# Rebalancing the two halves of each item's edge tiles (14/13 to 15/12) in the second GNN layer, with the PE's start-up wait adapted

A Trainium2 kernel in raw Bass, reviewed for correctness before it was run.

## The reference

~~~python
import numpy as np
import jax
import jax.numpy as jnp
def _softmax(x, axis=-1):
    return jax.nn.softmax(x, axis=axis)
def _gelu(x):
    return jax.nn.gelu(x, approximate=True)
def _silu(x):
    return jax.nn.silu(x)
def _sigmoid(x):
    return jax.nn.sigmoid(x)
def _layernorm(x, axis=-1, eps=1e-05):
    m = jnp.mean(x, axis=axis, keepdims=True)
    v = jnp.var(x, axis=axis, keepdims=True)
    return (x - m) / jnp.sqrt(v + eps)
def _scatter_add(tgt, idx, src, axis=0):
    return tgt.at[idx].add(src)
def _segment_sum(src, seg, n):
    return jax.ops.segment_sum(src, seg, n)
kernel_name = 'mk_gnn_preln_d2_gnn_r8_4fd009'
def setup_inputs(seed: int=0):
    np.random.seed(seed)
    _w = jnp.asarray
    def _rec_inputs():
        import jax
        import jax.numpy as jnp
        _gk = jax.random.key(seed)
        x = -0.0002117 + 1 * jax.random.normal(jax.random.fold_in(_gk, 1), (1250, 512), jnp.float32)
        _s = jax.random.randint(jax.random.fold_in(_gk, 2), (20000,), 0, 1250, jnp.int32)
        _d = jax.random.randint(jax.random.fold_in(_gk, 3), (20000,), 0, 1250, jnp.int32)
        _loop = jnp.arange(1250, dtype=jnp.int32)
        src = jnp.concatenate([_s, _d, _loop])
        dst = jnp.concatenate([_d, _s, _loop])
        _o = jnp.argsort(dst, stable=True)
        src = src[_o]
        dst = dst[_o]
        edge_attr_512 = -8.16379e-05 + 0.999858 * jax.random.normal(jax.random.fold_in(_gk, 12), (41250, 512), jnp.float32)
        return (x, src, dst, edge_attr_512)
    x, src, dst, edge_attr_512 = _rec_inputs()
    def _L0_gnn_setup():
        import jax, jax.numpy as jnp
        import numpy as np
        N_NODES = 6250
        N_EDGES = 50000
        IN_DIM = 512
        OUT_DIM = 512
        key = jax.random.key(seed)
        k1, k2, k3, k4 = jax.random.split(key, 4)
        x = jax.random.normal(k1, (N_NODES, IN_DIM), dtype=jnp.float32)
        edge_index = jax.random.randint(k2, (2, N_EDGES), 0, N_NODES, dtype=jnp.int64)
        W = jax.random.normal(k3, (OUT_DIM, IN_DIM), dtype=jnp.float32) / np.sqrt(IN_DIM)
        b = jax.random.normal(k4, (OUT_DIM,), dtype=jnp.float32) * 0.01
        return {'x': x, 'edge_index': edge_index, 'W': W, 'b': b}
    _L0_gnn_all = _L0_gnn_setup()
    _L0_gnn_in = {k: v for k, v in _L0_gnn_all.items() if k in ('W', 'b')}
    del _L0_gnn_all
    def _L1_gnn_setup():
        import jax, jax.numpy as jnp
        import numpy as np
        N_NODES = 2500
        N_EDGES = 25000
        N_SEG = 16
        EXTENT = 32
        N_PATHS = 64
        OP_SIZE = N_SEG * EXTENT
        key = jax.random.key(seed)
        k1, k2, k3, k4, k5, k6 = jax.random.split(key, 6)
        x_nodes = jax.random.normal(k1, (N_NODES, OP_SIZE), dtype=jnp.float32)
        x_edges = jax.random.normal(k2, (N_EDGES, OP_SIZE), dtype=jnp.float32)
        path_coeffs = jax.random.normal(k3, (N_PATHS,), dtype=jnp.float32)
        src = jax.random.randint(k4, (N_EDGES,), 0, N_NODES, dtype=jnp.int64)
        dst = jax.random.randint(k5, (N_EDGES,), 0, N_NODES, dtype=jnp.int64)
        path_indices = jax.random.randint(k6, (N_PATHS, 3), 0, N_SEG, dtype=jnp.int64)
        return {'x_nodes': x_nodes, 'x_edges': x_edges, 'path_coeffs': path_coeffs, 'src': src, 'dst': dst, 'path_indices': path_indices}
    _L1_gnn_all = _L1_gnn_setup()
    _L1_gnn_in = {k: v for k, v in _L1_gnn_all.items() if k in ('path_coeffs', 'path_indices')}
    del _L1_gnn_all
    return {'x': x, 'src': src, 'dst': dst, 'edge_attr_512': edge_attr_512, 'L0_gnn_W': _L0_gnn_in['W'], 'L0_gnn_b': _L0_gnn_in['b'], 'L1_gnn_path_coeffs': _L1_gnn_in['path_coeffs'], 'L1_gnn_path_indices': _L1_gnn_in['path_indices']}
def reference(x, src, dst, edge_attr_512, L0_gnn_W, L0_gnn_b, L1_gnn_path_coeffs, L1_gnn_path_indices):
    import jax
    import jax.numpy as jnp
    def _L0_gnn_ref(x, edge_index, W, b):
        import jax, jax.numpy as jnp
        import numpy as np
        N_NODES = 6250
        N_EDGES = 50000
        IN_DIM = 512
        OUT_DIM = 512
        n = x.shape[0]
        loops = jnp.arange(n, dtype=edge_index.dtype)
        row = jnp.concatenate([edge_index[0], loops])
        col = jnp.concatenate([edge_index[1], loops])
        deg = jax.ops.segment_sum(jnp.ones(row.shape[0], dtype=x.dtype), row, num_segments=n)
        dis = jax.lax.rsqrt(deg)
        norm = dis[row] * dis[col]
        h = x @ W.T + b
        out = jax.ops.segment_sum(norm[:, None] * h[row], col, num_segments=n)
        return jax.nn.relu(out)
    def _L1_gnn_ref(x_nodes, x_edges, path_coeffs, src, dst, path_indices):
        import jax, jax.numpy as jnp
        import numpy as np
        N_NODES = 2500
        N_EDGES = 25000
        N_SEG = 16
        EXTENT = 32
        N_PATHS = 64
        OP_SIZE = N_SEG * EXTENT
        n_nodes = x_nodes.shape[0]
        x1 = x_nodes[src].reshape(-1, N_SEG, EXTENT)
        x2 = x_edges.reshape(-1, N_SEG, EXTENT)
        i1, i2, i3 = (path_indices[:, 0], path_indices[:, 1], path_indices[:, 2])
        contrib = path_coeffs[None, :, None] * x1[:, i1, :] * x2[:, i2, :]
        edge_out = jnp.zeros((x2.shape[0], N_SEG, EXTENT), x_nodes.dtype).at[:, i3, :].add(contrib)
        out = jnp.zeros((n_nodes, OP_SIZE), x_nodes.dtype).at[dst].add(edge_out.reshape(-1, OP_SIZE))
        return out
    edge_index = jnp.stack([src, dst])
    h = jnp.maximum(_layernorm(x, axis=-1), 0.0)
    x = x + _L0_gnn_ref(h, edge_index, L0_gnn_W, L0_gnn_b)
    h = jnp.maximum(_layernorm(x, axis=-1), 0.0)
    x = x + _L1_gnn_ref(h, edge_attr_512, L1_gnn_path_coeffs, src, dst, L1_gnn_path_indices)
    return x
_drawn_inputs = setup_inputs
def setup_inputs(seed=0):
    import zlib
    import numpy as np
    out = dict(_drawn_inputs(seed))
    spreads = {}
    factors = {'L0_gnn_b': 7.841}
    for name, (base, spread) in spreads.items():
        noise = np.random.default_rng([zlib.crc32(name.encode()), seed]).standard_normal(out[name].shape)
        drawn = base * np.exp(spread * noise) if base else spread * noise
        out[name] = jnp.asarray(drawn.astype(out[name].dtype))
    for name, factor in factors.items():
        out[name] = (out[name] * factor).astype(out[name].dtype)
    return out
~~~

## The kernel before

This version passed the check below.

Parts that the change does not touch are left out, as marked.

~~~python
import concourse.bass as bass
from concourse import mybir
from contextlib import ExitStack
from itertools import count
def gnn_layers_kernel(nc, x, src, dst, edge_attr, W, bias, coeffs, paths, out):
    fp32, bf16, fp16 = mybir.dt.float32, mybir.dt.bfloat16, mybir.dt.float16
    i32, u32 = mybir.dt.int32, mybir.dt.uint32
    ALU, ACT, AX = mybir.AluOpType, mybir.ActivationFunctionType, mybir.AxisListType
    ds = bass.ds
    P = 128
    N, D = x.shape
    E = edge_attr.shape[0]
    NP = coeffs.shape[0]
    U = 32
    EPS = 1e-5
    C = -(-N // P)
    assert C % 2 == 0
    LAST = N - (C - 1) * P
    K = D // P
    S4 = 4
    M = P // S4
    NORMAL, LAST_ITEM = [7, 7, 7, 6], [7, 7, 6, 6]
    CUT = [[(0, 4), (0, 4), (0, 3), (0, 3)], [(4, 7), (4, 7), (3, 7), (3, 6)]]
    CUT_LAST = [[(0, 4), (0, 4), (0, 3), (0, 3)], [(4, 7), (4, 7), (3, 6), (3, 6)]]
    T = max(NORMAL)
    TI = sum(NORMAL)
    TB = sum(b - a for a, b in CUT[0])
    FULL = E // (P * TI)
    ITEMS = FULL + 1
    SIDES = S4 * ITEMS
    SF = S4 * FULL
    LAST_EDGE = FULL * P * TI
    TAIL = (E - LAST_EDGE) % P
    TR = LAST_ITEM[-1] - 1
    AT_LAST = FULL * TI
    AT_REST = AT_LAST + sum(LAST_ITEM[:-1])
    COLS = AT_REST + TR + 1
    assert (E - LAST_EDGE) // P + 1 == sum(LAST_ITEM) and TAIL > 0
    WINDOWS = N // M + 2
    PLACES = N // P + 2
    TOP = N + 2 * M - P
    FAR, STARTS, SPREADS, TURNS = SIDES, SIDES + ITEMS, SIDES + 2 * ITEMS, SIDES + 3 * ITEMS
    KEPT = SIDES + 4 * ITEMS
    G = 4
    PG = NP // G
    LATE = 14
    SURE = NP - LATE
    EDGE = 10
    assert SURE > (G - 1) * PG
    TURN = 2 * G
    MIX_AT, MIX_LAST = {1: [G - 1], 0: [G - 2], G: [0], 2 * G - 1: [1]}, {1: [G - 1], 0: [G - 2], G: [0], G + 2: [1]}
    MIX_END = [G - 2, G - 1]
    RING = 2 * T
    ROWS_A = 5
    LATER = 4
    DEG_A = 6
    CW = C * P
    AW = CW + M
    KW = C * M
    AWAY = 4096
    EXACT = 256
    EARLY = 3
    PARTS = 3
    AHEAD = 4
    NOWHERE = 8192
    BANK = 512
    SEGS = D // U
    FIELDS = [3, 3, 2]
    WORDS = [-(-NP // 3), -(-NP // 3), PG // 2]
    PAUSES = [PG // 4, 3 * PG // 4]
    def offsets(sizes):
        at = [0]
        for n in sizes:
            at.append(at[-1] + n)
        return at
    SIDE_AT, LAST_AT = offsets(NORMAL), offsets(LAST_ITEM)
    def by_partition(edges):
        items = edges[0:LAST_EDGE].rearrange("(i r) -> i r", r=P * TI)
        views = [items[:, P * SIDE_AT[s]:P * SIDE_AT[s + 1]].rearrange("i (p t) -> p i t", t=n) for s, n in enumerate(NORMAL)]
        for s, n in enumerate(LAST_ITEM[:-1] + [TR]):
            first = LAST_EDGE + P * LAST_AT[s]
            views.append(edges[first:first + P * n].rearrange("(p t) -> p t", t=n))
        return views + [edges[E - TAIL:E].rearrange("(p t) -> p t", t=1)]
    def side_columns(mem, s):
        return mem[:, 0:AT_LAST].rearrange("p (i c) -> p i c", c=TI)[:, :, SIDE_AT[s]:SIDE_AT[s + 1]]
    def last_columns(mem, s):
        return mem[:, AT_LAST + LAST_AT[s]:AT_LAST + LAST_AT[s + 1]]
    def by_column(mem):
        views = [side_columns(mem, s) for s in range(S4)] + [last_columns(mem, s) for s in range(S4 - 1)]
        return views + [mem[:, AT_REST:AT_REST + TR], mem[0:TAIL, AT_REST + TR:COLS]]
    def by_item(mem):
        return mem[:, 0:SF].rearrange("p (i s) -> p i s", s=S4)
    edge_items = edge_attr[0:LAST_EDGE, :].rearrange("(i r) d -> i r d", r=P * TI)
    edge_full = [edge_items[:, P * SIDE_AT[s]:P * SIDE_AT[s + 1], :].rearrange("i (p t) d -> p i (t d)", t=n)
                 for s, n in enumerate(NORMAL)]
    edge_last = []
    for s, n in enumerate(LAST_ITEM[:-1] + [TR]):
        first = LAST_EDGE + P * LAST_AT[s]
        edge_last.append(edge_attr[first:first + P * n, :].rearrange("(p t) d -> p (t d)", t=n))
    edge_tail = edge_attr[E - TAIL:E, :]
    h2_dram = nc.dram_tensor("h2_rows", (N, D), fp32).ap()
    def tiles_before(cut):
        return offsets([b - a for a, b in cut])
    ctx = ExitStack()
    with ctx:
        def sb(name, shape, dt):
            return ctx.enter_context(nc.sbuf_tensor(name, shape, dt))
        def sem(name):
            return ctx.enter_context(nc.semaphore(name))
        x1_mem = sb("x1_mem", [P, S4 * T * D], fp32)
        x2_mem = sb("x2_mem", [P, S4 * T * D], fp32)
        q_mem = sb("q_mem", [P, 2 * TB * PG * U], fp32)
        hot_mem = sb("hot_mem", [P, S4 * T * M], fp32)
        x1 = x1_mem[:, :].rearrange("p (t d) -> p t d", d=D)
        x2 = x2_mem[:, :].rearrange("p (t d) -> p t d", d=D)
        x1_segs, x2_segs = (mem[:, :].rearrange("p (t n u) -> p t n u", n=SEGS, u=U) for mem in (x1_mem, x2_mem))
        q = [q_mem[:, s * TB * PG * U:(s + 1) * TB * PG * U].rearrange("p (t n u) -> p t n u", n=PG, u=U)
             for s in range(2)]
        hot = hot_mem[:, :].rearrange("p (t n) -> p t n", n=M)
        class Carve:
            def __init__(self, mem):
                self.mem, self.at = mem, 0
            def take(self, words):
                self.at += words
                return self.mem[:, self.at - words:self.at]
        in_x2, in_x1, in_q = Carve(x2_mem), Carve(x1_mem), Carve(q_mem)
        w_rows = in_x2.take(K * D).rearrange("p (k n) -> p k n", k=K)
        wT = in_x2.take(K * D).rearrange("p (k n) -> p k n", k=K)
        h1 = in_x2.take(D)
        h1T = in_x2.take(D)
        key_hot = in_x2.take(RING * KW // 2).bitcast(bf16).rearrange("p (r n) -> p r n", r=RING)
        iota_h = in_x2.take(KW // 2).bitcast(fp16)
        row_hot = [hot_mem[:, s * T * P // 2:(s + 1) * T * P // 2].bitcast(bf16).rearrange("p (t n) -> p t n", n=P)
                   for s in range(2)]
        in_agg, in_hot = Carve(x2_mem), Carve(hot_mem)
        in_agg.take(sum(b - a for a, b in CUT[0][0:EARLY]) * D)
        counts_b = in_agg.take(C * CW // 2).bitcast(bf16).rearrange("p (c n) -> p c n", c=C)
        hw = in_x1.take((C + 1) * D).rearrange("p (c n) -> p c n", c=C + 1)
        xs = in_x1.take(C * D).rearrange("p (c n) -> p c n", c=C)
        y = in_x1.take(2 * D).rearrange("p (s n) -> p s n", s=2)
        h2 = in_x1.take(2 * D).rearrange("p (s n) -> p s n", s=2)
        rests = [y[:, 0, :], y[:, 1, :], h2[:, 0, :], h2[:, 1, :]]
        in_idx = Carve(in_x1.take(3 * COLS))
        src_i = in_idx.take(COLS).bitcast(i32)
        src_f = in_idx.take(COLS)
        dst_f = in_idx.take(COLS)
        stats = in_x1.take(C * 6).rearrange("p (c n) -> p c n", c=C)
        mv = in_x1.take(C * 2).rearrange("p (c n) -> p c n", c=C)
        rstd = in_x1.take(C)
        shift = in_x1.take(C)
        deg = in_x1.take(C)
        dis = in_x1.take(C)
        deg_max = in_x1.take(1)
        deg_max_all = in_x1.take(1)
        deg_max_i = in_x1.take(1).bitcast(i32)
        stats2 = in_x1.take(6)
        mv2 = in_x1.take(2)
        rs2 = in_x1.take(2 * 2).rearrange("p (s n) -> p s n", s=2)
        countsT = in_q.take(C * AW).rearrange("p (c n) -> p c n", c=C)
        dst_i = in_q.take(COLS).bitcast(i32)
        first_row = in_q.take(P)
        iota_i = in_x2.take(CW).bitcast(i32)
        spare = Carve(sb("spare", [P, 2740], fp32)[:, :])
        bias_b = spare.take(D)
        src_chunk = spare.take(COLS)
        minus_row = spare.take(COLS)
        src_row = spare.take(COLS)
        tmp_c = spare.take(COLS)
        keys = spare.take(TI)
        in_window = spare.take(TI)
        clamped = spare.take(TI)
        keys_next = spare.take(TI)
        span = spare.take(2 * SIDES)
        span_all = spare.take(2 * SIDES)
        after_counts = Carve(spare.mem)
        after_counts.take(D)
        laid = after_counts.take(5 * NP).rearrange("p (k n) -> p k n", k=5)
        laid_sum = after_counts.take(5 * NP).rearrange("p (k n) -> p k n", k=5)
        running = [after_counts.take(2 * NP) for i in range(2)]
        path_rows = after_counts.take(NP * 3).rearrange("p (n c) -> p n c", c=3)
        after_counts.at = max(after_counts.at, spare.at)
        path_rows_i = after_counts.take(NP * 3).bitcast(i32)
        path_cols_i = after_counts.take(3).bitcast(i32)
        path_vals = after_counts.take(5)
        places = after_counts.take(2)
        path_cols = after_counts.take(3)
        kept = after_counts.take(1)
        partition = after_counts.take(1)
        key_col = after_counts.take(1)
        number = laid[:, 0, :]
        key_row = laid[:, 1, :]
        same = laid[:, 2, :]
        before = laid[:, 3, :]
        first = laid[:, 4, :]
        repeats = laid_sum[:, 0, :]
        merged = laid_sum[:, 1, :]
        place_rows = laid_sum[:, 2:4, :]
        spread = laid_sum[:, 4, :]
        codes = running[0]
        ident = sb("ident", [P, P], fp32)[:, :]
        dst_rel = sb("dst_rel", [P, COLS], fp32)[:, :]
        src_cols = sb("src_cols", [P, COLS], i32)[:, :]
        src_now = sb("src_now", [P, TI], i32)
        iota_f = sb("iota_f", [P, M], fp32)
        shift_w = sb("shift_w", [P, WINDOWS], fp32)
        base_f = sb("base_f", [P, SIDES], fp32)
        meta = sb("meta", [P, KEPT + 1], i32)
        n_kept = meta[0:1, KEPT:KEPT + 1]
        iota_p = sb("iota_p", [P, P], fp32)
        place = sb("place", [P, P], fp32)
        row_of = sb("row_of", [P, ITEMS], fp32)
        over = sb("over", [P, ITEMS], fp32)
        pos = sb("pos", [P, 1], fp32)
        place_tmp = sb("place_tmp", [P, 5], fp32)
        lane = sb("lane", [P, 1], fp32)
        lane_i = sb("lane_i", [P, 1], i32)
        item_f = sb("item_f", [P, 3 * ITEMS], fp32)
        item_i = sb("item_i", [P, 3 * ITEMS], i32)
        pause = sb("pause", [P, 2 * TURN * (M // 2)], fp32)
        coef = sb("coef", [P, NP], fp32)
        packed = sb("packed", [1, sum(WORDS)], i32)
        zeros_b = sb("zeros_b", [1, BANK], bf16)
        rel = sb("rel", [P, 2, TI], fp32)
        S = sb("S", [P, NP * U], fp32)
# ... lines 225 to 233 left out
        psum = ctx.enter_context(nc.psum_tensor("psum", [P, 8 * BANK], fp32))
        ps = [psum[:, i * BANK:(i + 1) * BANK] for i in range(8)]
        key_sums = [psum[:, s * BANK:s * BANK + KW] for s in range(2)]
        MIX = 4
# ... lines 238 to 255 left out
        xs_stored = sem("xs_stored")
        x1_in = [[sem(f"x1_in{j}_{i}") for i in range(2)] for j in range(2)]
        x2_in = [sem(f"x2_in{j}") for j in range(2)]
        x1_last = [[sem(f"x1_last{j}_{i}") for i in range(2)] for j in range(2)]
# ... lines 260 to 324 left out
        def _(sp):
# ... lines 326 to 336 left out
            def load(item, turn):
                for j in range(2):
                    at = tiles_before(CUT[j])
                    sp.wait_ge(multiplied, group_before(turn, j * G + G - 1))
                    if j:
                        wait_rows(sp, x1_in[0], turn, TB)
                    for s in range(S4):
                        if j == 0 and s == EARLY:
                            sp.wait_ge(agg_summed, C)
                        a, b = CUT[j][s]
                        to = x2_mem[:, (j * TB + at[s]) * D:(j * TB + at[s + 1]) * D]
                        sp.dma_start(to, edge_full[s][:, ds(item, 1), a * D:b * D].rearrange("p b n -> p (b n)")
                                     ).then_inc(x2_in[j], 16)
            def load_last(again, turn):
                for j in range(2):
                    at = tiles_before(CUT_LAST[j])
                    sp.wait_ge(multiplied, group_before(turn, j * G + G - 1))
                    if j:
                        wait_rows(sp, x1_last[0], again, tiles_before(CUT_LAST[0])[-1])
                    for s in range(S4):
                        a, b = CUT_LAST[j][s]
                        first = j * TB + at[s]
                        n = min(b, TR if s == S4 - 1 else b) - a
                        sp.dma_start(x2_mem[:, first * D:(first + n) * D], edge_last[s][:, a * D:(a + n) * D]).then_inc(x2_last[j], 16)
# ... lines 361 to 380 left out
        def _(pool):
# ... lines 382 to 538 left out
            def gather(j, tiles, landed):
                for t in tiles:
                    now = src_now[:, j * TB + t:j * TB + t + 1].bitcast(u32)
                    pool.indirect_dma_start(x1[:, j * TB + t, :], None, h2_dram[:, :],
                                            bass.IndirectOffsetOnAxis(ap=now, axis=0)).then_inc(landed, 16)
            def gather_turn(item, n_place, start, turn, cuts, landed):
                col = item * TI
                for j in range(2):
                    n = tiles_before(cuts[j])[-1]
                    pool.wait_ge(multiplied, group_before(turn, j * G))
                    pool.sem_inc(pool_steps, 1)
                    nc.gpsimd.tensor_copy(src_now[:, j * TB:j * TB + n], src_cols[:, ds(col, n)]).then_inc(idx_copied, 1)
                    col = col + n
                    pool.wait_ge(idx_copied, turn * 2 + j + 1)
# ... lines 553 to 562 left out
            with pool.Fori(0, ITEMS - 1) as item:
                gather_item(item, CUT, x1_in)
            gather_item(ITEMS - 1, CUT_LAST, x1_last)
            total = pool.snap(**all_placed(turn_count))
            pool.wait_ge(out_added, total * 16 + 16)
        @block.vector
        def _(dve):
# ... lines 570 to 600 left out
            last_item = [ap[:, AT_LAST:COLS].rearrange("p (i c) -> p i c", i=1) for ap in (src_cols, src_i)]
            for (to, cols), cuts, sizes in ((full_items, CUT, NORMAL), (last_item, CUT_LAST, LAST_ITEM)):
                first, n = offsets(sizes), 0
                for cut in cuts:
# ... lines 605 to 770 left out
            def product_turn(again, turn, next_item):
                for j in range(2):
                    n = tiles_before(CUT[j])[-1]
                    wait_rows(dve, x1_in[j], turn, n)
                    dve.wait_ge(x2_in[j], turn * (16 * S4) + 16 * S4)
                    for g in range(G):
                        product_slot(turn, j * G + g, g, j * TB, n)
                        if j and g == 0:
                            many_next = item_turn_count(next_item)
                return many_next
            def product_last(again, turn):
                for j in range(2):
                    n = tiles_before(CUT_LAST[j])[-1]
                    wait_rows(dve, x1_last[j], again, n)
                    dve.wait_ge(x2_last[j], again * (16 * (S4 + j)) + 16 * (S4 + j))
                    for g in range(G):
                        product_slot(turn, j * G + g, g, j * TB, n)
            def item_turn_count(item):
                return dve.value_load(meta[0:1, TURNS + item:TURNS + item + 1], min_val=1, max_val=WINDOWS * PLACES)
# ... lines 790 to 805 left out
        def _(act):
# ... lines 807 to 859 left out
            save_features(C)
            total = act.snap(**all_turns(turn_count))
            act.wait_ge(counts_added, total * S4 + 2)
            for c in range(DEG_A):
                nc.scalar.activation(counts_b[:, c, :], countsT[:, c, 0:CW], ACT.Copy, accum_out=deg[:, c:c + 1]).then_inc(degrees_ready, 1)
            act.wait_ge(var_ready, 2)
            nc.scalar.activation(dis, dis, ACT.Sqrt).then_inc(root_ready, 1)
            for c in range(C + 1):
                if c < C:
                    act.wait_ge(g_ready, 3 + c)
                    nc.scalar.activation(parts[0][c], hw[:, c + 1, :], ACT.Copy).then_inc(parts_in[0], 1)
                m = c - 1
                if m >= 0:
                    act.wait_ge(rest_ready, m + 1)
                    nc.scalar.activation(parts[1][m], rests[m % 4], ACT.Copy).then_inc(parts_in[1], 1)
            act.wait_ge(parts_in[2], C)
            for c in range(C):
                rows = P if c < C - 1 else LAST
                act.wait_ge(agg_summed, c + 1)
                nc.scalar.activation(y[:, c % 2, :], ps[agg_bank(c)], ACT.Relu, scale=dis[:, c:c + 1]).then_inc(y_ready, 1)
                act.wait_ge(var_ready, c + 3)
                nc.scalar.activation(rs2[:, c % 2, 0:1], rs2[:, c % 2, 0:1], ACT.Sqrt).then_inc(root_ready, 1)
                act.wait_ge(xs_ready, 5 * c + 5)
                if c >= 2:
                    act.wait_ge(h2_stored[c % 2], 16 * (c // 2))
                nc.scalar.activation(h2[:, c % 2, :], xs[:, c, :], ACT.Relu, bias=rs2[:, c % 2, 1:2],
                                     scale=rs2[:, c % 2, 0:1]).then_inc(h2_ready, 1)
                act.dma_start(out[c * P:c * P + rows, :], xs[0:rows, c, :]).then_inc(xs_stored, 16)
                act.wait_ge(h2_ready, c + 1)
                act.dma_start(h2_dram[c * P:c * P + rows, :], h2[0:rows, c % 2, :]).then_inc(h2_stored[c % 2], 16)
            act.wait_ge(paths_ready, 1)
            slots = [act.alloc_register(f"slots_{n}") for n in range(WORDS[2])]
            act.load(slots, packed[0:1, WORDS[0] + WORDS[1]:sum(WORDS)])
            act.sem_inc(a_chain1, 4)
            act.wait_ge(items_ready, 2)
            turn_count = counter(act, "act_turn1")
            def place_sums(item, window, n, turn):
                v, late, shift_by, away = (place_tmp[:, i:i + 1] for i in range(4))
                def chain(step):
                    act.wait_ge(p_chain, turn * 6 + step)
                    act.sem_inc(scalar_steps, 1)
                nc.scalar.activation(v, row_of[:, ds(item, 1)], ACT.Identity, bias=shift_w[:, ds(window, 1)])
                nc.scalar.activation(shift_by, shift_w[:, ds(n * (P // M), 1)], ACT.Relu, bias=over[:, ds(item, 1)]).then_inc(p_chain, 1)
                chain(1)
                nc.scalar.activation(late, shift_w[:, ds(n * (P // M), 1)], ACT.Identity, scale=-1.0, bias=v).then_inc(p_chain, 1)
                chain(2)
                nc.scalar.activation(away, late, ACT.Relu, scale=-1.0).then_inc(p_chain, 1)
                chain(3)
                nc.scalar.activation(v, away, ACT.Identity, scale=float(AWAY), bias=late).then_inc(p_chain, 1)
                chain(4)
                nc.scalar.activation(pos[:, :], shift_by, ACT.Identity, bias=v).then_inc(p_chain, 1)
                chain(5)
                nc.scalar.activation(place[:, :], iota_p[:, :], ACT.Abs, scale=-1.0, bias=pos[:, :]).then_inc(p_chain, 1)
                chain(6)
                nc.scalar.activation(place[:, :], place[:, :], ACT.Relu, scale=-1.0, bias=1.0)
            def distances(item, window, turn, n):
                act.wait_ge(a_chain1, turn * 4 + 4)
                nc.scalar.activation(rel[:, 0, 0:n], dst_rel[:, ds(item * TI, n)], ACT.Identity, scale=-1.0).then_inc(a_chain1, 1)
                act.wait_ge(a_chain1, turn * 4 + 5)
                nc.scalar.activation(rel[:, 1, 0:n], rel[:, 0, 0:n], ACT.Identity,
                                     bias=shift_w[:, ds(window, 1)]).then_inc(a_chain1, 1)
                act.wait_ge(a_chain1, turn * 4 + 6)
            def destinations(cut, j, sizes, turn):
                at, first = tiles_before(cut), offsets(sizes)
                hots = hot[:, j * TB:j * TB + at[-1], :]
                for s in range(len(cut)):
                    for t in range(*cut[s]):
                        k = first[s] + t
                        last = nc.scalar.activation(hots[:, at[s] + t - cut[s][0], :], iota_f[:, :], ACT.Abs, bias=rel[:, 1, k:k + 1])
                last.then_inc(a_chain1, 1)
                act.wait_ge(a_chain1, turn * 4 + (7 + j))
                nc.scalar.activation(hots, hots, ACT.Relu, scale=-1.0, bias=1.0).then_inc(hot_ready, 1)
            def save(block):
                for p in range(block * PG, (block + 1) * PG):
                    if p < SURE:
                        sums = psum[:, p * U:(p + 1) * U]
                    else:
                        n = p - (NP - PG)
                        sums = psum[:, ds(unpack(act, slots[n // 2], n % 2, 2, NP * U), U)]
                    last = nc.scalar.activation(S[:, p * U:(p + 1) * U], sums, ACT.Copy, scale=coef[:, p:p + 1])
                last.then_inc(saved, 1)
            def save_last_block(turn):
                act.wait_ge(summed, group_before(turn, 2 * G - 1))
                save(G - 1)
            def save_mixed(turn):
                act.wait_ge(mixed, turn + 1)
                act.wait_ge(out_added, turn * 16 + 16)
                nc.scalar.activation(acc[:, :], ps[MIX], ACT.Copy).then_inc(acc_ready, 1)
            def sum_turn(item, window, n_place, turn, cuts, sizes):
                distances(item, window, turn, sum(sizes))
                act.wait_ge(summed, group_before(turn, G - 1))
                destinations(cuts[0], 0, sizes, turn)
                save_last_block(turn)
                destinations(cuts[1], 1, sizes, turn)
                save_mixed(turn)
                place_sums(item, window, n_place, turn)
                for block in range(G - 1):
                    act.wait_ge(summed, group(turn, G + block))
                    save(block)
            act.wait_ge(summed, TURN)
            nc.scalar.activation(place[:, :], acc[:, 0:P], ACT.Copy)
            save(G - 2)
            with act.Fori(0, ITEMS - 1) as item:
                placed_turns(act, item, turn_count, lambda w, n, turn: sum_turn(item, w, n, turn, CUT, NORMAL))
            placed_turns(act, ITEMS - 1, turn_count, lambda w, n, turn: sum_turn(ITEMS - 1, w, n, turn, CUT_LAST, LAST_ITEM))
            total = act.snap(**all_placed(turn_count))
            save_last_block(total)
        @block.tensor
        def _(pe):
            pe.wait_ge(zeros_set, 2)
            pe.sem_inc(counts_added, 1)
            pe.sem_inc(h1_transposed, 1)
            pe.sem_inc(h1T_ready, 1)
            nc.tensor.matmul(ps[7], acc[:, 0:P], acc[:, :], start=True, stop=True).then_inc(hw_summed, 1)
            nc.tensor.matmul(key_sums[1], acc[:, 0:P], acc[:, 0:KW], start=True, stop=True).then_inc(hots_used, TI)
            pe.wait_ge(ident_done, 1)
            pe.wait_ge(w_in, 16)
            for k in range(K):
                if k >= 2:
                    pe.wait_ge(wT_ready, k - 1)
                for o in range(K):
                    last = nc.tensor.transpose(ps[4 + k % 2][:, o * P:(o + 1) * P], w_rows[:, o, k * P:(k + 1) * P], ident)
                last.then_inc(w_transposed, 1)
            pe.wait_ge(meta_ready, 1)
            pe.wait_ge(wT_ready, K)
            pe.wait_ge(small_in, 16)
            turn_count = counter(pe, "pe_turn0")
            def transpose_features(c):
                pe.wait_ge(h1_ready, c + 1)
                pe.wait_ge(h1T_ready, c + 1)
                for k in range(K):
                    last = nc.tensor.transpose(ps[6][:, k * P:(k + 1) * P], h1[:, k * P:(k + 1) * P], ident)
                last.then_inc(h1_transposed, 1)
            def multiply_features(c):
                pe.wait_ge(hw_saved, c + 1)
                nc.tensor.matmul(ps[7], first_row, bias_b, start=True, stop=False)
                pe.wait_ge(h1T_ready, c + 2)
                for k in range(K):
                    last = nc.tensor.matmul(ps[7], h1T[:, k * P:(k + 1) * P], wT[:, k, :], start=False, stop=(k == K - 1))
                last.then_inc(hw_summed, 1)
            def count_turn(turn, sizes):
                first = offsets(sizes)
                for s in range(S4):
                    pe.wait_ge(rows_ready, turn * S4 + (s + 1))
                    pe.wait_ge(counts_added, turn * S4 + (s + 1))
                    for t in range(sizes[s]):
                        n = first[s] + t
                        pe.wait_ge(hots_ready, turn * TI + (n + 1 + TI))
                        nc.tensor.matmul(key_sums[s % 2], row_hot[s % 2][:, t, :], key_hot[:, n % RING, :], start=(t == 0),
                                         stop=(t == sizes[s] - 1)).then_inc(hots_used, 1 if n + 1 < first[-1] else TI - n)
            with pe.Fori(0, C) as item:
                transpose_features(item)
                item_turns(pe, item, turn_count, lambda w, turn, at: count_turn(turn, NORMAL))
                multiply_features(item)
            for item in range(C, ITEMS - 1):
                item_turns(pe, item, turn_count, lambda w, turn, at: count_turn(turn, NORMAL))
            item_turns(pe, ITEMS - 1, turn_count, lambda w, turn, at: count_turn(turn, LAST_ITEM))
            total = pe.snap(**all_turns(turn_count))
            pe.wait_ge(counts_added, total * S4 + 2)
            for n in range(22):
                nc.tensor.matmul(ps[4][0:M, 0:COLS], iota_f[:, :], dst_rel, start=True, stop=True)
            pe.wait_ge(degrees_ready, DEG_A)
            pe.wait_ge(deg_max_known, 1)
            largest = pe.value_load(deg_max_i[0:1, :], min_val=0, max_val=E + 1)
            def aggregate(counts, features):
                def add(c, m):
                    for rhs in features:
                        last = nc.tensor.matmul(ps[agg_bank(c)], counts[:, m, c * P:(c + 1) * P], rhs[m],
                                                start=(m == 0 and rhs is features[0]),
                                                stop=(m == C - 1 and rhs is features[-1]))
                    return last
                for m in range(C):
                    pe.wait_ge(parts_in[2], m + 1)
                    if m >= DEG_A:
                        pe.wait_ge(counts_b_ready, m - DEG_A + 1)
                    for c in range(AHEAD):
                        last = add(c, m)
                        if m == C - 1:
                            last.then_inc(agg_summed, 1)
                for c in range(AHEAD, C):
                    if c >= AHEAD + 4:
                        pe.wait_ge(y_ready, c - 3)
                    for m in range(C):
                        last = add(c, m)
                    last.then_inc(agg_summed, 1)
            with pe.If(largest < EXACT + 1):
                aggregate(counts_b, parts)
            with pe.If(largest > EXACT):
                aggregate(countsT, [[hw[:, c + 1, :] for c in range(C)]])
            pe.wait_ge(y_ready, C)
            turn_count = counter(pe, "pe_turn1")
            for g in range(G):
                last = nc.tensor.matmul(ps[g], zeros_b[:, 0:P], zeros_b[:, :], start=True, stop=True)
            last.then_inc(summed, TURN)
            nc.tensor.matmul(ps[MIX], zeros_b[:, 0:P], zeros_b[:, :], start=True, stop=True)
            pe.wait_ge(items_ready, 2)
            pe.wait_ge(paths_ready, 1)
            kept_n = pe.value_load(n_kept, min_val=SURE, max_val=NP)
            segs = [pe.alloc_register(f"segs_{n}") for n in range(WORDS[1])]
            pe.load(segs, packed[0:1, WORDS[0]:WORDS[0] + WORDS[1]])
            for i in range(2):
                pe.wait_ge(x1_in[0][i], 16 * (TB // 2))
            for n in range(12):
                nc.tensor.matmul(ps[5][0:M, 0:COLS], iota_f[:, :], dst_rel, start=True, stop=True)
            def mix(g, turn):
                if g == 0:
                    pe.wait_ge(acc_ready, turn + 1)
                    nc.tensor.matmul(ps[MIX], zeros_b[:, 0:P], zeros_b[:, :], start=True, stop=True)
                for p in range(g * PG, (g + 1) * PG):
                    at = unpack(pe, segs[p // 3], p % 3, 3, D)
                    last = nc.tensor.matmul(ps[MIX][:, ds(at, U)], place[:, :], S[:, p * U:(p + 1) * U], start=False, stop=True,
                                            skip_group_check=True)
                if g == G - 1:
                    last.then_inc(mixed, 1)
            def sum_slot(turn, s, cut):
                j, at = s // G, tiles_before(cut)
                pe.wait_ge(multiplied, group(turn, s))
                if s == 0:
                    pe.wait_ge(saved, turn * G + 2)
                def add(first, end):
                    for t in range(max(b - a for a, b in cut)):
                        for side, (a, b) in enumerate(cut):
                            if t < b - a:
                                k = at[side] + t
                                last = nc.tensor.matmul(ps[s % G][side * M:(side + 1) * M, first * U:end * U], hot[:, j * TB + k, :],
                                                        q[s % 2][:, k, first:end, :].rearrange("p n u -> p (n u)"),
                                                        start=(j == 0 and t == 0), stop=(j == 1 and t == b - a - 1))
                    return last
                if s % G < G - 1:
                    add(0, PG).then_inc(summed, 1)
                else:
                    with pe.If(kept_n > NP - PG + EDGE):
                        add(EDGE, PG)
                    add(0, EDGE).then_inc(summed, 1)
            def sum_turn(turn, cuts, mix_at):
                for j in range(2):
                    pe.wait_ge(hot_ready, turn * 2 + (j + 1))
                    for s in range(j * G, j * G + G):
                        sum_slot(turn, s, cuts[j])
                        for g in mix_at.get(s, []):
                            if j == 1:
                                pe.wait_ge(saved, turn * G + 3 + g)
                            mix(g, turn)
            with pe.Fori(0, ITEMS - 1) as item:
                product_turns(pe, item, turn_count, lambda again, turn: sum_turn(turn, CUT, MIX_AT))
            product_turns(pe, ITEMS - 1, turn_count, lambda again, turn: sum_turn(turn, CUT_LAST, MIX_LAST))
            total = pe.snap(**all_placed(turn_count))
            for g in MIX_END:
                pe.wait_ge(saved, total * G + (g - G + 3))
                mix(g, total)
_INS = ["x", "src", "dst", "edge_attr_512", "L0_gnn_W", "L0_gnn_b", "L1_gnn_path_coeffs", "L1_gnn_path_indices"]
def kernel(**inputs):
    import numpy as _np
    import concourse.bacc as _bacc
    from concourse import mybir as _mybir
    from concourse.bass_utils import run_bass_kernel_spmd as _run
    nc = _bacc.Bacc("TRN2", target_bir_lowering=False, num_devices=1)
    arrays, args = {}, []
    for name in _INS:
        a = _np.ascontiguousarray(inputs[name])
        arrays[f"in_{name}"] = a
        args.append(nc.dram_tensor(f"in_{name}", a.shape, _mybir.dt.from_np(a.dtype), kind="ExternalInput").ap())
    n, d = arrays["in_x"].shape
    args.append(nc.dram_tensor("out_0", (n + 64, d), _mybir.dt.float32, kind="ExternalOutput").ap())
    gnn_layers_kernel(nc, *args)
    r = _run(nc, [arrays], core_ids=[0])
    return r.results[0]["out_0"][:n]
~~~

## The change

Each full item has 27 edge tiles on four sides, and the PE works through the four sides in parallel quadrants, so a half costs as many rounds as its longest side. Moving one tile of the third side into the first half makes the rounds 4 and 3 instead of 4 and 4. The first half then holds 15 tiles and the second 12 (11 in the last item), and every offset follows through `TB` and `tiles_before`. The PE's wait before its warm-up matmuls now uses the shared row-counting helper, because 15 does not split into two equal halves.

~~~diff
--- before.py
+++ after.py
@@ -19,10 +19,10 @@
     K = D // P
     S4 = 4
     M = P // S4
     NORMAL, LAST_ITEM = [7, 7, 7, 6], [7, 7, 6, 6]
-    CUT = [[(0, 4), (0, 4), (0, 3), (0, 3)], [(4, 7), (4, 7), (3, 7), (3, 6)]]
-    CUT_LAST = [[(0, 4), (0, 4), (0, 3), (0, 3)], [(4, 7), (4, 7), (3, 6), (3, 6)]]
+    CUT = [[(0, 4), (0, 4), (0, 4), (0, 3)], [(4, 7), (4, 7), (4, 7), (3, 6)]]
+    CUT_LAST = [[(0, 4), (0, 4), (0, 4), (0, 3)], [(4, 7), (4, 7), (4, 6), (3, 6)]]
     T = max(NORMAL)
     TI = sum(NORMAL)
     TB = sum(b - a for a, b in CUT[0])
     FULL = E // (P * TI)
@@ -1056,10 +1056,9 @@
             pe.wait_ge(paths_ready, 1)
             kept_n = pe.value_load(n_kept, min_val=SURE, max_val=NP)
             segs = [pe.alloc_register(f"segs_{n}") for n in range(WORDS[1])]
             pe.load(segs, packed[0:1, WORDS[0]:WORDS[0] + WORDS[1]])
-            for i in range(2):
-                pe.wait_ge(x1_in[0][i], 16 * (TB // 2))
+            wait_rows(pe, x1_in[0], 0, TB)
             for n in range(12):
                 nc.tensor.matmul(ps[5][0:M, 0:COLS], iota_f[:, :], dst_rel, start=True, stop=True)
             def mix(g, turn):
                 if g == 0:
~~~

## The check

The check is the build for the chip, then a run in the instruction-level simulator with its race detector on. The run must end, and the outputs must be finite and agree with the reference within bounds. The ways it can end:

A. it passes
B. a data race: two accesses to the same memory (SBUF, PSUM or DRAM) that nothing orders, a PSUM bank conflict among them
C. a semaphore race: a wait that different increments can meet, or an increment or clear that is not ordered with a wait and can change what the wait sees
D. deadlock or hang: instructions wait on each other for ever, whether the build finds the cycle, the simulator stops, or the run times out
E. NaN or inf turns up in an output or on the way
F. wrong values: finite, but they differ from the reference by more than the check allows
G. a read of memory that was never written or still holds another tile's data, or an access out of bounds
H. the build refuses the kernel: no space, an operand or instruction that the hardware rules do not allow, or a check of the builder such as low-precision accumulation
I. the chip stops the program with an error

## The review, before the run

**Geometry.** `E` is 41250, so `FULL` is 11, `ITEMS` is 12, `TR` is 5, `TAIL` is 34 and `COLS` is 323. The new cuts cover the sides exactly. `CUT` gives 4+4+4+3 = 15 and 3+3+3+3 = 12, which sums to `TI` = 27. `CUT_LAST` gives 15 and 3+3+2+3 = 11, which sums to 26. Both first halves equal `TB`, so `j * TB` is right for full and last items. `x1`, `x2` and `hot` hold 28 tiles and need 27. The tail tile stays at index 25, which full items have already filled with finite data.

**PE accumulation.** `start=(j == 0 and t == 0)` and `stop=(j == 1 and t == b - a - 1)` are per side. The shortened side of `CUT_LAST[1]` stops at t = 1. Each side keeps its own 32-partition quadrant. Safe.

**Row semaphores.** `x1_in[0]` now counts 15 rows per turn over two semaphores. The old `16 * (TB // 2)` would have waited for 7 on each and missed one gather. `wait_rows(pe, x1_in[0], 0, TB)` uses the helper that SP and DVE use. That helper already met an odd count: the old second half had 13 tiles. At turn 0 these gathers need no later PE work, so this wait adds no cycle. The next turn's gathers wait on `multiplied`, behind DVE's own row wait.

**x2 loads.** There are still four DMAs per half, and five in the last half, against `16 * S4` and `16 * (S4 + j)`. Safe.

**Early loads against the aggregation.** Three sides load before `agg_summed`. They now cover words 0–6144 instead of 0–5632. `in_agg.take(...)` reserves the same sum, so `counts_b` moves to 6144–12544. The early loads reach further into `key_hot` (5120–7360). They already overlapped its first slots, so SP must already wait for the counting to end; that wait is in omitted lines. Side 3 still waits for `agg_summed`.

**x1 reuse.** The first half's gathers now reach word 7680, so they cover `xs` chunks 0–3 instead of 0–2. The old gathers already needed the `xs` stores and every `h2` row finished. One more chunk needs no new edge if that wait is for all stores, as the single `xs_stored` suggests.

**hot and q.** `destinations` and `sum_slot` use the same `j * TB` and `at`. `q` is sized from `TB`, and its two slots become 0–7680 and 7680–15360. The phase-one `countsT`, `dst_i` and `first_row` end at 13571 and are dead before any product, through the gather → `h2_stored` → `agg_summed` chain.

**Space, the place that deserves least trust.** `q_mem` grows by 4096 bytes per partition, from 57344 to 61440. The visible SBUF tensors come to about 207.1 KB (decimal). `acc`, apparently [P, 512] fp32, brings that to about 209.2 KB. The Trainium skill's SBUF page leaves about 208 KiB, which is 212992 bytes. Some 3.8 KB remains for padding and the omitted lines 225–233.

Those lines probably also place `parts`: 30 bf16 rows of 256 words. The room behind `counts_b` in `x2_mem` shrinks from 2304 to 1792 words, which is nine rows down to seven. The room behind `first_row` in `q_mem` grows from 765 to 1789 words, two rows to six. A packing that fills rooms as they come has more space than before. A fixed nine rows in `in_agg` would run past the tensor and stop the build. `Carve.take` checks nothing itself. No shown line closes this, but `in_agg` derives its reservation from `CUT`, which suggests the layout was meant to follow the cut.

**Numerics.** The same products are summed, split differently between halves, in fp32 PSUM. Index reordering and the reads of `rel` both follow the cuts.

Chances: A 0.68, B 0.07, C 0.03, D 0.03, E 0.01, F 0.03, G 0.02, H 0.12, I 0.01.

Forecast: A

## The result

The version passed the check. It also gave the right result on a Trainium2 chip.

## An earlier try

An earlier version of this change failed with a semaphore race:

~~~text
SemaphoreRace: PE (I-34171) waits for semaphore $151 x1_in0_1 >= 112, which can be met by Pool (I-719) (incremented it to 16), Pool (I-722) (incremented it to 32), Pool (I-725) (incremented it to 48), Pool (I-728) (incremented it to 64), Pool (I-731) (incremented it to 80), Pool (I-734) (incremented it to 96), Pool (I-737) (incremented it to 112) and also by Pool (I-722) (incremented it to 32), Pool (I-725) (incremented it to 48), Pool (I-728) (incremented it to 64), Pool (I-731) (incremented it to 80), Pool (I-734) (incremented it to 96), Pool (I-737) (incremented it to 112), Pool (I-740) (incremented it to 128): on hardware the wait may pass after either.
~~~

From that version to this one:

~~~diff
--- before.py
+++ after.py
@@ -1051,20 +1051,19 @@
             for g in range(G):
                 last = nc.tensor.matmul(ps[g], zeros_b[:, 0:P], zeros_b[:, :], start=True, stop=True)
             last.then_inc(summed, TURN)
             nc.tensor.matmul(ps[MIX], zeros_b[:, 0:P], zeros_b[:, :], start=True, stop=True)
             pe.wait_ge(items_ready, 2)
             pe.wait_ge(paths_ready, 1)
             kept_n = pe.value_load(n_kept, min_val=SURE, max_val=NP)
             segs = [pe.alloc_register(f"segs_{n}") for n in range(WORDS[1])]
             pe.load(segs, packed[0:1, WORDS[0]:WORDS[0] + WORDS[1]])
-            for i in range(2):
-                pe.wait_ge(x1_in[0][i], 16 * (TB // 2))
+            wait_rows(pe, x1_in[0], 0, TB)
             for n in range(12):
                 nc.tensor.matmul(ps[5][0:M, 0:COLS], iota_f[:, :], dst_rel, start=True, stop=True)
             def mix(g, turn):
                 if g == 0:
                     pe.wait_ge(acc_ready, turn + 1)
                     nc.tensor.matmul(ps[MIX], zeros_b[:, 0:P], zeros_b[:, :], start=True, stop=True)
                 for p in range(g * PG, (g + 1) * PG):
                     at = unpack(pe, segs[p // 3], p % 3, 3, D)
                     last = nc.tensor.matmul(ps[MIX][:, ds(at, U)], place[:, :], S[:, p * U:(p + 1) * U], start=False, stop=True,
~~~

## Which parts matter

Each of these was run through the same check:

- the change without its part at lines 23 to 24 (from `CUT = [[(0, 4), (0, 4), (0, 3), (0, 3)], [(4, 7), (4, 7), (3, 7), (3, `) of the kernel before: passed the check
- the change without its part at lines 1060 to 1061 (from `for i in range(2):`) of the kernel before: failed with a semaphore race ("SemaphoreRace: PE (I-34171) waits for semaphore $151 x1_in0_1 >= 112, which can be met by Pool (I-719) (incremented it to 16), Pool (I-722) (incremented it to 32), Pool (I-725) (incremented it to 48), Pool (I-728) (incremented it to 64), Pool (I-731) (incremented it to 80), Pool (I-734) (incremented it to 96), Pool (I-737) (incremented it to 112) and also by Pool (I-722) (incremented it to 32), Pool (I-725) (incremented it to 48), Pool (I-728) (incremented it to 64), Pool (I-731) (incremented it to 80), Pool (I-734) (incremented it to 96), Pool (I-737) (")

## Why

**The PE's start-up wait decides it.** `TB` rises from 14 to 15. The old loop, `pe.wait_ge(x1_in[0][i], 16 * (TB // 2))`, asks for 16 × 7 = 112 on each of two semaphores. With 14 gathers, 7 and 7, that means all of them. With 15 it does not.

The earlier try kept this loop and failed on `x1_in0_1 >= 112`. The tool lists eight increments of that semaphore, up to 128. It names two sets of seven that meet the wait: I-719 to I-737 and I-722 to I-740. Seven of eight does not say which rows have landed. Gathers in flight finish independently, and the Trainium skill's page "DMA: Bandwidth & Descriptors" warns about counting completions of two DMAs in flight on one semaphore.

The loop waits on `x1_in0_0` first and drew no report, which fits a split of 7 and 8.

`wait_rows(pe, x1_in[0], 0, TB)` replaces the loop, and this version passes. The runs with a part left out agree. New cuts with the old loop fail with the same race. Old cuts with the new call pass, so the helper also serves 14 rows. Its body is among the omitted lines, but it already served an odd count: the old second half had 3 + 3 + 4 + 3 = 13 tiles, waited for by `wait_rows(dve, x1_in[j], turn, n)`.

The warm-up matmuls behind this wait read `iota_f` and `dst_rel`, not `x1`. The real sums wait for `multiplied`. In the shown lines no operand depends on the short wait; the check refuses it as an ambiguous wait all the same.

**Halves.** `CUT` gives 15 and 12 tiles, `CUT_LAST` 15 and 11. Both first halves equal `TB`, so `j * TB` addresses the second half in `x1`, `x2` and `hot` for every item. Had only `CUT` changed, the last item's first half would hold 14 tiles, and the second would still start at slot 15. Its `x1_last` waits follow `CUT_LAST`. That mix was not run.

**Early loads against `counts_b`.** Sides 0 to 2 load before `agg_summed`, now into words 0 to 6144 of `x2_mem`. `counts_b` starts at 6144 because `in_agg.take(sum(b - a for a, b in CUT[0][0:EARLY]) * D)` follows the cut. A fixed 11 tiles would have left it at 5632, under the twelfth tile's load, while the PE may still read it. That was not run.

**Row gathers over `xs`.** Fifteen rows end at word 7680, the end of `xs` chunk 3. The first half overwrites one more chunk than before. The wait for the stores is not in the shown lines; the race detector found nothing here.

**PSUM groups.** `start=(j == 0 and t == 0)` and `stop=(j == 1 and t == b - a - 1)` are taken per side, and each side writes its own 32 partitions, so the shorter third side in `CUT_LAST[1]` closes correctly.

**Space.** `q_mem` grows to 2 × 15 × 16 × 32 × 4 = 61440 bytes per partition. The build accepted the total.

**Not settled.** No timing is shown, so the gain from 4 + 3 rounds instead of 4 + 4 is unmeasured. The mean degree is 41250 / 1250 = 33, so the `largest > EXACT` branch was very probably not run. How the omitted lines place `parts` is unknown beyond the fact that it worked.

## On a chip

The version also gave the right result on a Trainium2 chip. The race report for the earlier try says that on hardware the short wait may pass after either set of increments; no run shows what a chip does with that version. Speed on the chip is shown by nothing.

## The review in hindsight

The forecast A was right. The deciding step was "The old `16 * (TB // 2)` would have waited for 7 on each and missed one gather", together with the remark that the helper had already met an odd count of 13. The earlier try confirms it on `x1_in0_1`.

The sentence stops short in one respect: it does not say that more than one set of seven of the eight gathers could meet the wait, so it never names the semaphore race that the old loop would have raised. It also leaves out that the warm-up matmuls read no gathered row.

The place marked as least trusted, space and the packing in omitted lines, turned out sound. The shown lines could not close it, so 0.12 on H was a fair reserve. The arithmetic on `counts_b` at 6144 and the gathers ending at 7680 holds.

## What to carry to other kernels

When a tile count changes parity, look for every wait that divides it by a fixed number of semaphores: `n // 2` is exact only for even `n`. A wait for fewer DMA completions than may be in flight together on one semaphore does not say which of them landed, and the race detector refused it here although no shown operand depends on it. Use one helper for all waiters on a set of semaphores, so that the count is derived in one place.
